# A change to a kernel

A Trainium2 kernel in raw Bass. Each change is traced through the code before it is run; then its result is given, and at the end why.

## The inputs

From the reference program:

~~~python
kernel_name = 'mk_xattn_ffn_d2_seqx_r8_79aa1a'
~~~

The reference program's inputs, by name, type and shape:

~~~text
x: float32 [32, 128, 128]
ctx_1024: float32 [32, 128, 128]
mask_Bx1xSxS2_ik0: int32 [32, 1, 128, 128]
L0_xattn_Wqkv: float32 [384, 128]
L0_xattn_Wout: float32 [128, 128]
L0_xattn_b_out: float32 [128]
L0_xattn_Wgate: float32 [128, 128]
L0_xattn_b_gate: float32 [128]
L0_xattn_gamma: float32 [128]
L0_xattn_beta: float32 [128]
L0_ffn_wqkv: float32 [2, 128, 1536]
L0_ffn_q_scale: float32 [2, 64]
L0_ffn_k_scale: float32 [2, 64]
L0_ffn_wo: float32 [2, 512, 128]
L0_ffn_ln_g: float32 [2, 128]
L0_ffn_ln_b: float32 [2, 128]
L0_ffn_w1: float32 [2, 128, 682]
L0_ffn_b1: float32 [2, 682]
L0_ffn_w2: float32 [2, 341, 128]
L0_ffn_b2: float32 [2, 128]
L1_xattn_Wq: float32 [128, 128]
L1_xattn_bq: float32 [128]
L1_xattn_Wk: float32 [128, 128]
L1_xattn_bk: float32 [128]
L1_xattn_Wv: float32 [128, 128]
L1_xattn_bv: float32 [128]
L1_xattn_Wo: float32 [128, 128]
L1_xattn_bo: float32 [128]
L1_ffn_gate_w: float32 [128, 8]
L1_ffn_gate_b: float32 [8]
L1_ffn_sw1: float32 [128, 128]
L1_ffn_sb1: float32 [128]
L1_ffn_sw2: float32 [128, 128]
L1_ffn_sb2: float32 [128]
L1_ffn_w1: float32 [8, 128, 128]
L1_ffn_b1: float32 [8, 128]
L1_ffn_w2: float32 [8, 128, 128]
L1_ffn_b2: float32 [8, 128]
~~~

## The kernel

This version passes the check below. Parts that the changes do not touch are left out, as marked.

~~~python
from contextlib import ExitStack
import concourse.bass as bass
import numpy as np
from concourse import mybir
F32 = mybir.dt.float32
BF16 = mybir.dt.bfloat16
I32 = mybir.dt.int32
U32 = mybir.dt.uint32
ALU = mybir.AluOpType
ACT = mybir.ActivationFunctionType
AX = mybir.AxisListType
P = 128
NSEQ = 32
PAIRS = NSEQ // 2
GROUP = 4
STEPS = NSEQ // GROUP // 2
NH, ND = 16, 8
WH, WD = 8, 64
# ... lines 19 to 25 left out
CF = {}
# ... lines 27 to 32 left out
CB = {}
# ... lines 34 to 40 left out
class Chain:
    def __init__(self, eng, sem, step, per_step):
        self.eng, self.sem, self.base, self.per_step, self.n = eng, sem, step * per_step, per_step, 0
    def tag(self, ins):
        ins.then_inc(self.sem, 1)
        self.n += 1
    def wait(self):
        self.eng.wait_ge(self.sem, self.base + self.n)
    def end(self):
        assert self.n == self.per_step, (self.n, self.per_step)
def slot_head(slot):
    return 8 * (slot // 8) + 2 * (slot % 4) + slot % 8 // 4
def within(p, count):
    return not isinstance(p, int) or 0 <= p < count
def wait_of(eng, sem, p, per_step, k):
    if not isinstance(p, int) or p >= 0:
        eng.wait_ge(sem, p * per_step + k)
def run_steps(eng, step, count, ahead, behind):
    for it in range(-ahead, behind):
# ... lines 60 to 62 left out
    for it in range(count - ahead, count + behind):
        step(it)
def narrow_stage(nc, g, first):
    tag = "n1_" if first else "n2_"
    with ExitStack() as ctx:
        def sb(name, shape, dt):
            return ctx.enter_context(nc.sbuf_tensor(tag + name, shape, dt))
        def ps(name, shape, dt):
            return ctx.enter_context(nc.psum_tensor(tag + name, shape, dt))
# ... lines 72 to 75 left out
        x_all, z_all, ctx_all, cf, cb = g["x"], g["z"], g["ctx"], g["cf"], g["cb"]
        xn_all = z_all
        ident, identb = cf[:, CF["ident"]], cb[:, CB["ident"]]
# ... lines 79 to 88 left out
        z_in = [sb(f"z_in{u}", [P, 2, P], F32) for u in range(2)]
        xT = [sb(f"xT{u}", [P, 2, P], F32) for u in range(2)]
# ... lines 91 to 95 left out
        qT = [sb(f"qT{u}", [P, NH // 2, P], BF16) for u in range(2)]
        kT = [sb(f"kT{u}", [P, NH // 2, P], BF16) for u in range(2)]
        v_next = [sb(f"v_next{u}", [P, P], F32) for u in range(2)]
        vaug = [sb(f"vaug{u}", [P, NH, 32], F32) for u in range(2)]
        negmax = [sb(f"negmax{u}", [P, NH], F32) for u in range(2)]
        negrest = [sb(f"negrest{u}", [P, NH], F32) for u in range(2)]
        shift = [sb(f"shift{u}", [P, 2, NH], BF16) for u in range(2)]
        shiftT = [sb(f"shiftT{u}", [2 * NH, P], BF16) for u in range(2)]
        prob = [sb(f"prob{u}", [P, NH, P], F32) for u in range(2)]
        oT = [sb(f"oT{u}", [P, 4, P], F32) for u in range(2)]
        rsum = [sb(f"rsum{u}", [P, NH], F32) for u in range(2)]
        att = [sb(f"att{u}", [P, P], F32) for u in range(2)]
        attT = [sb(f"attT{u}", [P, P], F32) for u in range(2)]
        aoT = [sb(f"aoT{u}", [P, P], F32) for u in range(2)]
        gate = [sb(f"gate{u}", [P, P], F32) for u in range(2)]
# ... lines 111 to 116 left out
        front = [ps(f"front{u}", [P, 512], F32) for u in range(2)]
        tile = [ps(f"tile{u}", [P, 1024], F32) for u in range(2)]
        obank = [ps(f"obank{u}", [P, 512], F32) for u in range(2)]
        stats_ready, rstd_ready = sem("stats_ready"), sem("rstd_ready")
        z_ready, ctx_ready = sem("z_ready"), sem("ctx_ready")
        zT_ready, xT_ready, qkv_ready, v_ready = sem("zT_ready"), sem("xT_ready"), sem("qkv_ready"), sem("v_ready")
        rot_ready, split_ready, vaug_ready = sem("rot_ready"), sem("split_ready"), sem("vaug_ready")
        stackT_ready, qT_ready, kT_ready = sem("stackT_ready"), sem("qT_ready"), sem("kT_ready")
        scores_ready, max_done = sem("scores_ready"), sem("max_done")
        shift_ready, shiftT_psum, shiftT_ready = sem("shift_ready"), sem("shiftT_psum"), sem("shiftT_ready")
        shifted_ready, exp_done, pv_ready = sem("shifted_ready"), sem("exp_done"), sem("pv_ready")
        oT_ready, o_ready, att_ready = sem("oT_ready"), sem("o_ready"), sem("att_ready")
        attT_psum, attT_ready, ao_ready, aoT_ready = sem("attT_psum"), sem("attT_ready"), sem("ao_ready"), sem("aoT_ready")
        gate_psum, gate_ready, x_done = sem("gate_psum"), sem("gate_ready"), sem("x_done")
        ones_set = sem("ones_set")
        dve_norm, dve_rot, dve_shift, dve_out = sem("dve_norm"), sem("dve_rot"), sem("dve_shift"), sem("dve_out")
# ... lines 133 to 141 left out
        def _(dve):
# ... lines 143 to 165 left out
            def norm_again(p, ch):
# ... lines 167 to 170 left out
                wait_of(dve, zT_ready, p - 1, 2, 2)
                for u in range(2):
                    dve.tensor_scalar(z_in[u][:, 1, :], ctx_all[:, 2 * p + u, :], mv[:, u, 1, 0:1],
                                      rstd[:, 2 * u + 1:2 * u + 2], ALU.subtract,
                                      ALU.mult).then_inc(ctx_ready, 1)
# ... lines 176 to 185 left out
            def normed(p):
                dve.wait_ge(rstd_ready, p * NORMS + NORMS)
                wait_of(dve, zT_ready, p - 1, 2, 2)
                source = xn_all if first else x_all
                for u in range(2):
                    dve.tensor_scalar(z_in[u][:, 0, :], source[:, 2 * p + u, :], mv[:, u, 0, 0:1],
                                      rstd[:, 2 * u:2 * u + 1], ALU.subtract, ALU.mult).then_inc(z_ready, 1)
            def rotate(p, u, ch):
                if first and isinstance(p, int) and p == 0:
# ... lines 195 to 197 left out
                qk = front[u][:, 0:2 * P]
                if first:
# ... lines 200 to 203 left out
                        cf[:, CF["rope_s"]].rearrange("p (h t r) -> p h t r", t=2, r=4), ALU.mult))
                    ch.wait()
                    dve.tensor_tensor(rot[u][:, :], rot[u][:, :], rot_b[u][:, :], ALU.add).then_inc(rot_ready, 1)
                else:
                    ch.tag(dve.tensor_tensor(rot[u][:, :], qk, g["row_n2"][:, 0:2 * P], ALU.add))
                    ch.wait()
# ... lines 210 to 234 stand in the diff
                ch.tag(dve.reciprocal(rsum[u][:, :], o[:, :, ND]))
                ch.wait()
# ... lines 237 to 242 stand in the diff
                    if first:
                        xn = xn_all[:, 2 * p + u, :]
                        dve.wait_ge(gate_ready, p * 2 + u + 1)
                        ch.tag(dve.tensor_tensor(with_out[u][:, :], obank[u][:, 256:384], g["row_n1"][:, 0:P],
                                                 ALU.add))
                        ch.wait()
                        ch.tag(dve.tensor_tensor(mix[u][:, 0, :], with_out[u][:, :], xn, ALU.subtract))
                        ch.wait()
                        ch.tag(dve.scalar_tensor_tensor(out=mix[u][:, 1, :], in0=gate[u][:, :], scalar=1.0,
# ... lines 252 to 257 left out
                    else:
                        dve.wait_ge(ao_ready, p * 2 + u + 1)
                        ch.tag(dve.tensor_tensor(mix[u][:, 0, :], obank[u][:, P:2 * P], g["row_n2"][:, 3 * P:4 * P],
# ... lines 261 to 263 left out
            def z_norm_stats(p):
                ch = Chain(dve, dve_z, p, 1)
                dve.wait_ge(x_done, p * 2 + 2)
                settle(dve, g["passed"])
                for u in range(2):
                    last = dve.bn_stats(z_stats[:, u, :], x_all[:, 2 * p + u, :])
                ch.tag(last)
                ch.wait()
                settle(dve, g["passed"])
                for u in range(2):
                    last = dve.bn_aggr(z_mv[:, u, :], z_stats[:, u, :])
                last.then_inc(z_stats_ready, 1)
                ch.end()
            def z_normed(p):
                dve.wait_ge(z_rstd_ready, p + 1)
                for u in range(2):
                    dve.tensor_scalar(z_all[:, 2 * p + u, :], x_all[:, 2 * p + u, :], z_mv[:, u, 0:1],
                                      z_rstd[:, u:u + 1], ALU.subtract, ALU.mult)
            def step(it):
                norm, project, attend, after = it + 2, it + 1, it, it - 1
# ... lines 284 to 319 stand in the diff
            run_steps(dve, step, PAIRS, 2, 2)
        @block.gpsimd
        def _(pool):
            if first:
                pool.memset(g["ones_row"][:, :], 1.0).then_inc(g["set_up"], 1)
                pool.memset(g["minus_half"][:, :], -0.5).then_inc(g["set_up"], 1)
# ... lines 326 to 337 left out
            def inverse_deviation(p, n, ch):
                pool.wait_ge(stats_ready, p * NORMS + n + 1)
                settle(pool, g["passed"])
                of = slice(0, 2 if first else 1)
# ... lines 342 to 345 left out
            def split(p, u, ch):
                wait_of(pool, stackT_ready, p - 1, 2, u + 1)
# ... lines 348 to 381 left out
            def step(it):
                norm, project = it + 2, it + 1
                if within(it, PAIRS):
                    for u in range(2):
                        pool.wait_ge(v_ready, it * 2 + u + 1)
                        wait_of(pool, pv_ready, it - 1, 2, u + 1)
                        settle(pool, g["passed"])
                        by_head = lambda ap: ap.rearrange("p (h r) -> p h r", r=ND)
                        if first:
# ... lines 391 to 394 left out
                if within(norm, PAIRS):
                    ch_norm = Chain(pool, pool_norm, norm, NORMS)
                    inverse_deviation(norm, 0, ch_norm)
                if within(project, PAIRS):
                    ch_split = Chain(pool, pool_split, project, 8)
                    split(project, 0, ch_split)
                if within(norm, PAIRS) and first:
                    inverse_deviation(norm, 1, ch_norm)
                if within(project, PAIRS):
                    split(project, 1, ch_split)
                    ch_split.end()
                if within(it - 1, PAIRS):
                    z_inverse_deviation(it - 1)
                if within(norm, PAIRS):
                    ch_norm.end()
            run_steps(pool, step, PAIRS, 2, 1)
        @block.scalar
        def _(act):
            if first:
                act.wait_ge(g["tables_loaded"], g["tables_count"])
            def take_values(p, u):
# ... lines 416 to 471 stand in the diff
            if first:
                pe.wait_ge(g["tables_loaded"], g["tables_count"])
                pe.wait_ge(g["set_up"], 3)
            def stack_pair(u, h):
                rows = slice(SLOT * (h % 2), SLOT * (h % 2) + SLOT)
# ... lines 477 to 483 stand in the diff
                        last = pe.transpose(into[:, pair * P:(pair + 1) * P],
                                            stack[u][:, which, 2 * pair:2 * pair + 2, :]
                                            .rearrange("p h s -> p (h s)"), identb)
                last.then_inc(stackT_ready, 1)
            def transpose_inputs(p, u):
                pe.wait_ge(z_ready, p * 2 + u + 1)
                pe.wait_ge(ctx_ready, p * 2 + u + 1)
                wait_of(pe, rot_ready, p - 1, 2, u + 1)
                pe.transpose(front[u][:, 0:P], z_in[u][:, 0, :], ident)
                pe.transpose(front[u][:, P:2 * P], z_in[u][:, 1, :], ident).then_inc(zT_ready, 1)
            def project_inputs(p, u):
                pe.wait_ge(xT_ready, p * 2 + u + 1)
                for which, at in ((0, 0), (1, P), (1, 2 * P)):
                    last = pe.matmul(front[u][:, at:at + P], xT[u][:, which, :], wqkv[:, at:at + P], start=True,
                                     stop=True)
                last.then_inc(qkv_ready, 1)
            def scores(p, u, c):
                if c == 0:
# ... lines 502 to 508 stand in the diff
                                  heads(g["neg_mask"][:, 2 * p + u, :]), start=True, stop=False,
                                  skip_group_check=True)
                for j in range(8):
                    slot = 4 * (j % 2) + j // 2
                    q, k = stack_pair(u, slot_head(8 * c + slot))
                    last = pe.matmul(tile[u][:, P * slot:P * (slot + 1)], q, k, start=first, stop=True,
                                     skip_group_check=True)
                last.then_inc(scores_ready, 1)
            def shifted_scores(p, u, c):
# ... lines 518 to 524 stand in the diff
                        for t in range(3):
                            pe.matmul(bank, identb, heads(bias3[:, t, :]), start=(t == 0), stop=False,
                                      skip_group_check=True)
                    else:
                        pe.matmul(bank, identb, heads(g["neg_maskT"][:, 2 * p + u, :]), start=True, stop=False,
                                  skip_group_check=True)
                for j in range(8):
                    slot = 4 * (j % 2) + j // 2
                    q, k = stack_pair(u, slot_head(8 * c + slot))
                    pe.matmul(tile[u][:, P * slot:P * (slot + 1)], k, q, start=False, stop=False,
                              skip_group_check=True)
                for slot in range(8):
                    last = pe.matmul(tile[u][:, P * slot:P * (slot + 1)], pick[:, 8 * c + slot, :],
                                     shiftT[u][:, :], start=False, stop=True, skip_group_check=True)
                last.then_inc(shifted_ready, 1)
            def values(p, u, c):
                if c == 0:
# ... lines 542 to 548 stand in the diff
                    last = pe.matmul(obank[u][row:row + 32, P * (h // 4):P * (h // 4) + P], vaug[u][:, h, :],
                                     prob[u][:, slot, :], start=True, stop=True)
                return last
            def turn_back(p, u):
                pe.wait_ge(oT_ready, p * 2 + u + 1)
                for n in range(4):
                    last = pe.transpose(obank[u][:, n * P:(n + 1) * P], oT[u][:, n, :], ident)
                last.then_inc(o_ready, 1)
            def transpose_attended(p, u):
                pe.wait_ge(att_ready, p * 2 + u + 1)
                pe.transpose(obank[u][:, 0:P], att[u][:, :], ident).then_inc(attT_psum, 1)
            def project_attended(p, u):
                pe.wait_ge(attT_ready, p * 2 + u + 1)
                if first:
                    pe.matmul(obank[u][:, 2 * P:3 * P], attT[u][:, :], wout, start=True, stop=True)
                    pe.matmul(obank[u][:, P:2 * P], wout, attT[u][:, :], start=True,
                              stop=True).then_inc(ao_ready, 1)
                else:
                    pe.matmul(obank[u][:, P:2 * P], attT[u][:, :], wout, start=True,
                              stop=True).then_inc(ao_ready, 1)
            def project_gate(p, u):
                pe.wait_ge(aoT_ready, p * 2 + u + 1)
                pe.matmul(obank[u][:, 384:512], g["ones_row"][0:1, :], g["row_n1"][0:1, P:2 * P], start=True,
# ... lines 572 to 622 stand in the diff
def mask_stage(nc, g):
    N = 2 * GROUP
    with ExitStack() as ctx:
        row_max = ctx.enter_context(nc.sbuf_tensor("mk_row_max", [P, NSEQ], F32))
        mask = ctx.enter_context(nc.sbuf_tensor("mk_mask", [P, NSEQ, P], I32))
        turned = [ctx.enter_context(nc.psum_tensor(f"mk_turned{k}", [P, 512], F32)) for k in range(NSEQ // N)]
# ... lines 629 to 640 left out
        def _(dve):
# ... lines 642 to 645 left out
            for k, seqs in enumerate(parts):
                dve.wait_ge(neg_mask_ready, k + 1)
                dve.tensor_reduce(row_max[:, seqs], g["neg_mask"][:, seqs, :], AX.X, ALU.max).then_inc(
                    row_max_ready, 1)
            dve.wait_ge(row_max_ready, NSEQ // N)
            dve.tensor_scalar(g["q_scale"][:, :, 0], row_max[:, :], 0.0, float(ND) ** -0.5, ALU.is_equal, ALU.mult)
# ... lines 652 to 677 left out
def wide_stage(nc, g, layer, s, glu):
    with ExitStack() as ctx:
        def sb(name, shape, dt):
            return ctx.enter_context(nc.sbuf_tensor("w_" + name, shape, dt))
        def ps(name, shape, dt):
            return ctx.enter_context(nc.psum_tensor("w_" + name, shape, dt))
        z_all, cf, cb = g["z"], g["cf"], g["cb"]
        ident, identb = cf[:, CF["ident"]], cb[:, CB["ident"]]
# ... lines 686 to 702 left out
        negmax = [sb(f"negmax{u}", [P, WH], F32) for u in range(2)]
        prob = [sb(f"prob{u}", [P, WH, P], F32) for u in range(2)]
# ... lines 705 to 707 left out
        attT = [sb(f"attT{u}", [P, 4, P], F32) for u in range(2)]
# ... lines 709 to 711 left out
        obank = ps("obank", [P, 512], F32)
        block = ctx.enter_context(nc.Block())
        n0 = layer * PAIRS
        def wait(eng, name, p, per_step, k):
            if not isinstance(p, int) or p >= 0:
                eng.wait_ge(s[name], (n0 + p) * per_step + k)
# ... lines 718 to 724 left out
        def _(dve):
# ... lines 726 to 758 left out
            def row_max(p, u):
                wait(dve, "scores_ready", p, 2, u + 1)
                dve.tensor_reduce(negmax[u][:, :], tile[u][:, :].rearrange("p (h k) -> p h k", h=WH), AX.X,
                                  ALU.max, negate=True).then_inc(s["max_ready"], 1)
            def divide(p, u):
                for half in range(2):
                    slots = slice(4 * half, 4 * half + 4)
                    wait(dve, "exp_done", p, 4, 2 * u + half + 1)
                    dve.reciprocal(inv_sum[u][:, slots], row_sum[u][:, slots]).then_inc(s["inv_sum_ready"], 1)
                    wait(dve, "inv_sum_ready", p, 4, 2 * u + half + 1)
                    dve.tensor_tensor(prob[u][:, slots, :], prob[u][:, slots, :],
                                      inv_sum[u][:, slots].unsqueeze(2).broadcast_to([P, 4, P]),
                                      ALU.mult).then_inc(s["prob_ready"], 1)
# ... lines 772 to 775 left out
            def add_to_z(p, u):
                wait(dve, "out_ready", p, 2, u + 1)
                zb = z_all[:, 2 * p + u, :]
                dve.tensor_tensor(zb, zb, obank[:, 0:P], ALU.add).then_inc(s["z_done"], 1)
            def step(it):
                project, after = it + 1, it - 1
                is_now, is_next, is_last = within(it, PAIRS), within(project, PAIRS), within(after, PAIRS)
# ... lines 783 to 811 left out
        def _(pool):
# ... lines 813 to 824 left out
            def take_values(p, u):
                wait(pool, "v_ready", p, 2, u + 1)
                wait(pool, "pv_ready", p - 1, 2, u + 1)
                settle(pool, g["passed"])
                pool.tensor_scalar(value[u][:, :, :].rearrange("p h r -> p (h r)"), v_next[u][:, :], 1.0, 0.0,
                                   ALU.mult, ALU.add).then_inc(s["v_taken"], 1)
# ... lines 831 to 837 left out
            def step(it):
# ... lines 839 to 841 left out
                is_now, is_next = within(it, PAIRS), within(project, PAIRS)
# ... lines 843 to 857 left out
        def _(act):
            act.wait_ge(s["edge_ready"], 2 * layer + 2)
            settle(act, g["passed"])
            def copy_z(p, u):
                act.activation(zc[u][:, :], z_all[:, 2 * p + u, :], ACT.Copy).then_inc(s["zc_ready"], 1)
            def shift_tokens(p, u):
                wait(act, "zT_ready", p, 1, 1)
                at = P * u
                act.activation(hT[u][0:WD, :], v_bank[0:WD, at:at + P], ACT.Copy)
                act.activation(hT[u][WD:P, 1:P], v_bank[WD:P, at:at + P - 1], ACT.Copy).then_inc(s["hT_ready"], 1)
            def take_qk(p, u):
                wait(act, "qk_ready", p, 2, u + 1)
                wait(act, "rot_ready", p - 1, 2, u + 1)
                act.activation(raw[u][:, :], qk_bank[:, :], ACT.Copy).then_inc(s["raw_ready"], 1)
                act.activation(square[u][:, :], qk_bank[:, :], ACT.Square).then_inc(s["square_ready"], 1)
            def take_v(p, u):
                wait(act, "v_psum", p, 2, u + 1)
                wait(act, "v_taken", p - 1, 2, u + 1)
                act.activation(v_next[u][:, :], v_bank[:, :], ACT.Copy).then_inc(s["v_ready"], 1)
            def take_qkT(p, u):
                wait(act, "qkT_psum", p, 2, u + 1)
                act.activation(qkT[u][:, :, :].rearrange("p h k -> p (h k)"), tile[u][:, :],
                               ACT.Copy).then_inc(s["qkT_ready"], 1)
            def exponentials(p, u, half):
                wait(act, "max_ready", p, 2, u + 1)
                for slot in range(4 * half, 4 * half + 4):
                    last = act.activation(prob[u][:, slot, :], tile[u][:, slot * P:(slot + 1) * P], ACT.Exp,
                                          bias=negmax[u][:, slot:slot + 1], accum_out=row_sum[u][:, slot:slot + 1])
                last.then_inc(s["exp_done"], 1)
            def take_second_probT(p):
                wait(act, "probT_psum", p, 2, 2)
                act.activation(probT[1][:, :, :].rearrange("p h q -> p (h q)"), tile[1][:, :], ACT.Copy).then_inc(
                    s["second_probT_ready"], 1)
            def take_attT(p, u):
                wait(act, "pv_ready", p, 2, u + 1)
                act.activation(attT[u][:, :, :].rearrange("p c q -> p (c q)"), obank[:, :],
                               ACT.Copy).then_inc(s["attT_ready"], 1)
            def step(it):
                project, after = it + 1, it - 1
                is_now, is_next, is_last = within(it, PAIRS), within(project, PAIRS), within(after, PAIRS)
# ... lines 898 to 930 left out
        def _(pe):
# ... lines 932 to 934 left out
            def transpose_z(p):
# ... lines 936 to 939 left out
                last.then_inc(s["zT_ready"], 1)
# ... lines 941 to 959 left out
            def scores(p, u):
                wait(pe, "qkT_ready", p, 2, u + 1)
                for half in range(2):
                    bank = tile[u][:, 512 * half:512 * half + 512]
                    pe.matmul(bank, identb, band.unsqueeze(1).broadcast_to([P, 4, P]), start=True, stop=False,
                              skip_group_check=True)
                for j in range(8):
                    slot = 4 * (j % 2) + j // 2
                    h = slot_head(slot)
                    rows = slice(WD * (h % 2), WD * (h % 2) + WD)
                    last = pe.matmul(tile[u][:, P * slot:P * (slot + 1)], qkT[u][rows, h // 2, :],
                                     qkT[u][rows, WH // 2 + h // 2, :], start=False, stop=True,
                                     skip_group_check=True)
                last.then_inc(s["scores_ready"], 1)
# ... lines 974 to 979 left out
            def times_values(p, u):
# ... lines 981 to 990 left out
                last.then_inc(s["pv_ready"], 1)
            def project_attended(p, u):
                wait(pe, "attT_ready", p, 2, u + 1)
                for c in range(4):
                    last = pe.matmul(obank[:, 0:P], attT[u][:, c, :], wo[:, c, :], start=(c == 0), stop=(c == 3))
                last.then_inc(s["out_ready"], 1)
            def step(it):
                project, after = it + 1, it - 1
                is_now, is_next, is_last = within(it, PAIRS), within(project, PAIRS), within(after, PAIRS)
# ... lines 1000 to 1044 left out
    sp.dma_start(g["before"][1:P, seqs, :], g["z"][0:P - 1, seqs, WD:P]).then_inc(sem, 16)
def glu_stage(nc, g, layer, s, wide):
    with ExitStack() as ctx:
        def sb(name, shape, dt):
            return ctx.enter_context(nc.sbuf_tensor("m_" + name, shape, dt))
        def ps(name, shape, dt):
            return ctx.enter_context(nc.psum_tensor("m_" + name, shape, dt))
        z_all, cf = g["z"], g["cf"]
        ident = cf[:, CF["ident"]]
        N = GROUP * P
        LAST = CHUNKS[2][1]
        w1, w2, b1, ln, before = g["glu_w1"], g["glu_w2"], g["glu_b1"], g["glu_ln"], g["before"]
# ... lines 1057 to 1065 left out
        gate = [ps(f"gate{i}", [P, N], F32) for i in range(2)]
# ... lines 1067 to 1070 left out
        def wait(eng, name, p, per_step, k):
            if not isinstance(p, int) or p >= 0:
                eng.wait_ge(s[name], (n0 + p) * per_step + k)
# ... lines 1074 to 1081 left out
        def _(dve):
# ... lines 1083 to 1130 left out
            def step(it):
                norm, after = it + 1, it - 1
                is_now, is_next, is_last = within(it, STEPS), within(norm, STEPS), within(after, STEPS)
# ... lines 1134 to 1178 left out
        def _(act):
            act.wait_ge(s["b1_loaded"], 96 * layer + 96)
            settle(act, g["passed"])
            def step(it):
                for i in range(6):
                    c, rows = i % 3, CHUNKS[i % 3][1]
                    wait(act, "gate_ready", it, 6, i + 1)
                    chunk_before(act, "gated_ready", it, i)
                    act.activation(gel[i % 2][0:rows, :], gate[i % 2][0:rows, :], ACT.Gelu,
                                   bias=b1[0:rows, 1, c:c + 1]).then_inc(s["gel_ready"], 1)
# ... lines 1189 to 1192 left out
        def _(pe):
# ... lines 1194 to 1199 left out
            def project_chunk(p, i):
# ... lines 1201 to 1205 left out
                pe.matmul(gate[i % 2][0:rows, :], w1[:, HID + at:HID + at + rows], hT[u][:, :], start=True,
                          stop=True).then_inc(s["gate_ready"], 1)
# ... lines 1208 to 1221 left out
            def step(it):
                norm, after = it + 1, it - 1
                is_now, is_next, is_last = within(it, STEPS), within(norm, STEPS), within(after, STEPS)
# ... lines 1225 to 1240 left out
def expert_stage(nc, g, out):
    with ExitStack() as ctx:
        def sb(name, shape, dt):
            return ctx.enter_context(nc.sbuf_tensor("x_" + name, shape, dt))
        def ps(name, shape, dt):
            return ctx.enter_context(nc.psum_tensor("x_" + name, shape, dt))
        def sem(name):
            return ctx.enter_context(nc.semaphore("x_" + name))
        x_all, z_all, cf = g["x"], g["z"], g["cf"]
        ident, iota = cf[:, CF["ident"]], cf[:, CF["iota"]]
        N = GROUP * P
        E, ALL = EXPERTS, EXPERTS + 1
        TILES = NSEQ // GROUP
        HALF = NSEQ // 2
# ... lines 1255 to 1263 left out
        prob = [sb(f"prob{k}", [P, HALF, E], F32) for k in range(2)]
# ... lines 1265 to 1276 left out
        turn_ready, zT_ready, logits_ready, logits_read = (sem("turn_ready"), sem("zT_ready"), sem("logits_ready"),
# ... lines 1278 to 1285 left out
        def _(dve):
            ch = Chain(dve, routed, 0, 20)
            for half in range(2):
# ... lines 1289 to 1297 left out
                dve.tensor_tensor(less[half][:, :, :], logits[half][:, :, :], each(top[half][:, :]),
                                  ALU.subtract).then_inc(less_ready, 1)
# ... lines 1300 to 1325 left out
                dve.tensor_tensor(weight[:, HALF * half:HALF * (half + 1), 0:E], picked[half][:, :, :],
                                  prob[half][:, :, :], ALU.mult).then_inc(weight_ready, 1)
# ... lines 1328 to 1357 left out
        def _(act):
            for half in range(2):
                for i in range(TILES // 2 * half, TILES // 2 * (half + 1)):
                    act.wait_ge(turn_ready, i + 1)
                    act.activation(zT_all[:, GROUP * i:GROUP * (i + 1), :].rearrange("p n t -> p (n t)"),
                                   turn[i % 2][:, :], ACT.Copy).then_inc(zT_ready, 1)
            for half in range(2):
                act.wait_ge(less_ready, half + 1)
                act.activation(raised[half][:, :, :], less[half][:, :, :], ACT.Exp).then_inc(raised_ready, 1)
# ... lines 1367 to 1371 left out
            with act.Fori(0, TILES) as t:
                for e in range(ALL):
                    act.wait_ge(hid_ready, t * ALL + e + 1)
                    act.activation(hg[e % 3][:, :], hid[e % 3][:, :], ACT.Gelu,
                                   bias=b1[:, e:e + 1]).then_inc(hg_ready, 1)
# ... lines 1377 to 1432 left out
def program(nc, d, out):
    with ExitStack() as ctx:
        def sb(name, shape, dt=F32):
            return ctx.enter_context(nc.sbuf_tensor(name, shape, dt))
        def sem(name):
            return ctx.enter_context(nc.semaphore(name))
# ... lines 1439 to 1506 left out
def constants():
# ... lines 1508 to 1522 left out
    scale = base[None, :] ** ((t - P // 2) / f(32))[:, None]
# ... lines 1524 to 1564 left out
~~~

## The check

Each version is built for the chip and then run in the instruction-level simulator with its race detector on. The run must end, and the outputs must be finite and agree with the reference within bounds. A version can fail by a data race, a semaphore race, a deadlock, NaN or inf, wrong values, a read of memory that it has not written, or a refusal by the build. The simulator fills memory that was never written with NaN and refuses most reads of bytes that still belong to an earlier tile. The race detector takes semaphore waits and drains, with what follows from them, as order. Queue order serves between TensorE's matmuls and transposes, except in the row-tile case below; on another engine it does not order a compute instruction's write after an earlier compute instruction's read, whatever the distance. It also counts as data races, when nothing orders them, two engines on one PSUM bank and 32-partition quadrant, reads included; two matmuls from different row tiles of one tiling mode into one bank and quadrant; and two Pool instructions in which different Q7 cores both read or both write the same 16 partitions, the cores being counted from each operand's start partition. A wait on an engine's compute instruction covers its earlier compute instructions. Most reads of SBUF or PSUM bytes last written under another tensor's name are refused, padding included.

## Change 1, to the kernel above

~~~diff
--- before.py
+++ after.py
@@ -210,25 +210,18 @@
                     dve.tensor_scalar(rot[u][:, 0:P], rot[u][:, 0:P], g["q_scale"][:, 2 * p + u, :], None,
                                       ALU.mult).then_inc(rot_ready, 1)
             def row_max(p, c, u):
-                dve.wait_ge(scores_ready, p * 4 + 2 * c + u + 1)
+                dve.wait_ge(scores_ready, p * 4 + 2 * u + c + 1)
                 dve.tensor_reduce(negmax[u][:, 8 * c:8 * c + 8], tile[u][:, :].rearrange("p (h k) -> p h k", h=8),
                                   AX.X, ALU.max, negate=True).then_inc(max_done, 1)
-            def shifts(p):
-                ch = Chain(dve, dve_shift, p, 4)
-                dve.wait_ge(max_done, p * 4 + 4)
-                for u in range(2):
-                    ch.tag(dve.tensor_copy(shift[u][:, 0, :], negmax[u][:, :]))
-                ch.wait()
-                for u in range(2):
-                    ch.tag(dve.tensor_tensor(negrest[u][:, :], negmax[u][:, :], shift[u][:, 0, :], ALU.subtract))
-                ch.wait()
-                for u in range(2):
-                    dve.tensor_copy(shift[u][:, 1, :], negrest[u][:, :]).then_inc(shift_ready, 1)
-                for u in range(2):
-                    dve.wait_ge(shiftT_psum, p * 2 + u + 1)
-                    dve.tensor_copy(shiftT[u][:, :],
-                                    tile[u][0:2 * NH, 0:64].bitcast(BF16)).then_inc(shiftT_ready, 1)
-                ch.end()
+            def shifts(p, u, ch):
+                dve.wait_ge(max_done, p * 4 + 2 * u + 2)
+                ch.tag(dve.tensor_copy(shift[u][:, 0, :], negmax[u][:, :]))
+                ch.wait()
+                ch.tag(dve.tensor_tensor(negrest[u][:, :], negmax[u][:, :], shift[u][:, 0, :], ALU.subtract))
+                ch.wait()
+                dve.tensor_copy(shift[u][:, 1, :], negrest[u][:, :]).then_inc(shift_ready, 1)
+                dve.wait_ge(shiftT_psum, p * 2 + u + 1)
+                dve.tensor_copy(shiftT[u][:, :], tile[u][0:2 * NH, 0:64].bitcast(BF16)).then_inc(shiftT_ready, 1)
             def divide(p, u, ch):
                 dve.wait_ge(o_ready, p * 2 + u + 1)
                 o = obank[u][:, :].rearrange("p (h r) -> p h r", r=32)
@@ -237,6 +230,10 @@
                 dve.tensor_tensor(att[u][:, :].rearrange("p (h r) -> p h r", r=ND), o[:, :, 0:ND],
                                   rsum[u][:, :].unsqueeze(2).broadcast_to([P, NH, ND]),
                                   ALU.mult).then_inc(att_ready, 1)
+            def take_qT(p, u):
+                dve.wait_ge(stackT_ready, p * 2 + u + 1)
+                dve.tensor_copy(qT[u][:, :, :].rearrange("p h q -> p (h q)"),
+                                tile[u][:, 0:512].bitcast(BF16)).then_inc(qT_ready, 1)
             def add_to_x(p, ch):
                 for u in range(2):
                     xb = x_all[:, 2 * p + u, :]
@@ -284,36 +281,41 @@
                 if within(norm, PAIRS):
                     ch_norm = Chain(dve, dve_norm, norm, 4 if first else 3)
                     norm_stats(norm, ch_norm)
-                if within(attend, PAIRS):
-                    for u in range(2):
-                        dve.wait_ge(stackT_ready, attend * 2 + u + 1)
-                        dve.tensor_copy(qT[u][:, :, :].rearrange("p h q -> p (h q)"),
-                                        tile[u][:, 0:512].bitcast(BF16)).then_inc(qT_ready, 1)
-                if within(after, PAIRS):
+                is_now, is_next, is_last = within(attend, PAIRS), within(project, PAIRS), within(after, PAIRS)
+                if is_now:
+                    ch_shift = Chain(dve, dve_shift, attend, 4)
+                    take_qT(attend, 0)
+                if is_last:
                     ch_out = Chain(dve, dve_out, after, 10 if first else 4)
-                for u in range(2):
-                    if within(attend, PAIRS):
-                        row_max(attend, 0, u)
-                    if within(after, PAIRS):
-                        divide(after, u, ch_out)
-                if within(project, PAIRS):
+                    divide(after, 0, ch_out)
+                if is_now:
+                    row_max(attend, 0, 0)
+                    take_qT(attend, 1)
+                    row_max(attend, 1, 0)
+                    shifts(attend, 0, ch_shift)
+                if is_last:
+                    divide(after, 1, ch_out)
+                if is_now:
+                    row_max(attend, 0, 1)
+                if is_next:
                     ch_rot = Chain(dve, dve_rot, project, 4 if first else 2)
                     rotate(project, 0, ch_rot)
-                if within(attend, PAIRS):
-                    for u in range(2):
-                        row_max(attend, 1, u)
-                    shifts(attend)
-                if within(project, PAIRS):
+                if is_now:
+                    row_max(attend, 1, 1)
+                    shifts(attend, 1, ch_shift)
+                    ch_shift.end()
+                if is_last:
+                    add_to_x(after, ch_out)
+                    ch_out.end()
+                if is_next:
                     rotate(project, 1, ch_rot)
                     ch_rot.end()
                 if within(it - 2, PAIRS):
                     z_normed(it - 2)
+                if is_last:
+                    z_norm_stats(after)
                 if within(norm, PAIRS) and first:
                     norm_again(norm, ch_norm)
-                if within(after, PAIRS):
-                    add_to_x(after, ch_out)
-                    ch_out.end()
-                    z_norm_stats(after)
                 if within(norm, PAIRS):
                     normed(norm)
                     ch_norm.end()
@@ -416,56 +418,76 @@
                 act.wait_ge(qkv_ready, p * 2 + u + 1)
                 wait_of(act, vaug_ready, p - 1, 2, u + 1)
                 act.activation(v_next[u][:, :], front[u][:, 2 * P:3 * P], ACT.Copy).then_inc(v_ready, 1)
+            def take_kT(p, u):
+                act.wait_ge(stackT_ready, p * 2 + u + 1)
+                act.activation(kT[u][:, :, :].rearrange("p h k -> p (h k)"), tile[u][:, 512:1024].bitcast(BF16),
+                               ACT.Copy).then_inc(kT_ready, 1)
+            def take_inputs(p, u):
+                act.wait_ge(zT_ready, p * 2 + u + 1)
+                zT = front[u][:, 0:2 * P]
+                out = xT[u][:, :, :].rearrange("p s t -> p (s t)")
+                if first:
+                    act.activation(out, zT, ACT.Identity, scale=g["cols"][:, 0:1],
+                                   bias=g["cols"][:, 1:2]).then_inc(xT_ready, 1)
+                else:
+                    act.activation(out, zT, ACT.Copy).then_inc(xT_ready, 1)
+            def copy_context(p):
+                wait_of(act, zT_ready, p - 1, 2, 2)
+                for u in range(2):
+                    act.activation(z_in[u][:, 1, :], ctx_all[:, 2 * p + u, :], ACT.Copy).then_inc(ctx_ready, 1)
+            def take_attT(p, u):
+                act.wait_ge(attT_psum, p * 2 + u + 1)
+                act.activation(attT[u][:, :], obank[u][:, 0:P], ACT.Copy).then_inc(attT_ready, 1)
+            def take_aoT(p, u):
+                act.wait_ge(ao_ready, p * 2 + u + 1)
+                act.activation(aoT[u][:, :], obank[u][:, P:2 * P], ACT.Identity,
+                               bias=g["cols"][:, 2:3]).then_inc(aoT_ready, 1)
+            def half_tanh(p, u):
+                act.wait_ge(gate_psum, p * 2 + u + 1)
+                act.activation(gate[u][:, :], obank[u][:, 384:512], ACT.Tanh, scale=0.5).then_inc(gate_ready, 1)
+            def exponentials(p, u, c):
+                act.wait_ge(shifted_ready, p * 4 + 2 * u + c + 1)
+                act.activation(prob[u][:, 8 * c:8 * c + 8, :].rearrange("p h q -> p (h q)"), tile[u][:, :],
+                               ACT.Exp).then_inc(exp_done, 1)
+            def take_oT(p, u):
+                act.wait_ge(pv_ready, p * 2 + u + 1)
+                act.activation(oT[u][:, :, :].rearrange("p g q -> p (g q)"), obank[u][:, :],
+                               ACT.Copy).then_inc(oT_ready, 1)
             def step(it):
                 norm, project, after = it + 2, it + 1, it - 1
-                if within(it, PAIRS):
-                    for u in range(2):
-                        act.wait_ge(stackT_ready, it * 2 + u + 1)
-                        act.activation(kT[u][:, :, :].rearrange("p h k -> p (h k)"),
-                                       tile[u][:, 512:1024].bitcast(BF16), ACT.Copy).then_inc(kT_ready, 1)
-                if within(project, PAIRS):
-                    for u in range(2):
-                        act.wait_ge(zT_ready, project * 2 + u + 1)
-                        zT = front[u][:, 0:2 * P]
-                        out = xT[u][:, :, :].rearrange("p s t -> p (s t)")
-                        if first:
-                            act.activation(out, zT, ACT.Identity, scale=g["cols"][:, 0:1],
-                                           bias=g["cols"][:, 1:2]).then_inc(xT_ready, 1)
-                        else:
-                            act.activation(out, zT, ACT.Copy).then_inc(xT_ready, 1)
+                is_now, is_next, is_last = within(it, PAIRS), within(project, PAIRS), within(after, PAIRS)
+                if is_now:
+                    take_kT(it, 0)
+                if is_next:
+                    take_inputs(project, 0)
+                    take_inputs(project, 1)
+                if is_now:
+                    take_kT(it, 1)
+                if is_next:
                     take_values(project, 0)
-                    if first:
-                        take_values(project, 1)
+                if is_last:
+                    take_attT(after, 0)
                 if within(norm, PAIRS) and not first:
-                    wait_of(act, zT_ready, norm - 1, 2, 2)
-                    for u in range(2):
-                        act.activation(z_in[u][:, 1, :], ctx_all[:, 2 * norm + u, :], ACT.Copy).then_inc(ctx_ready, 1)
-                if within(after, PAIRS):
-                    for u in range(2):
-                        act.wait_ge(attT_psum, after * 2 + u + 1)
-                        act.activation(attT[u][:, :], obank[u][:, 0:P], ACT.Copy).then_inc(attT_ready, 1)
-                if within(project, PAIRS) and not first:
+                    copy_context(norm)
+                if is_last and first:
+                    take_aoT(after, 0)
+                if is_last:
+                    take_attT(after, 1)
+                if is_now:
+                    exponentials(it, 0, 0)
+                if is_last and first:
+                    take_aoT(after, 1)
+                if is_next:
                     take_values(project, 1)
-                if within(after, PAIRS):
-                    if first:
-                        for u in range(2):
-                            act.wait_ge(ao_ready, after * 2 + u + 1)
-                            act.activation(aoT[u][:, :], obank[u][:, P:2 * P], ACT.Identity,
-                                           bias=g["cols"][:, 2:3]).then_inc(aoT_ready, 1)
-                        for u in range(2):
-                            act.wait_ge(gate_psum, after * 2 + u + 1)
-                            act.activation(gate[u][:, :], obank[u][:, 384:512], ACT.Tanh,
-                                           scale=0.5).then_inc(gate_ready, 1)
-                if within(it, PAIRS):
-                    for c in range(2):
-                        for u in range(2):
-                            act.wait_ge(shifted_ready, it * 4 + 2 * c + u + 1)
-                            act.activation(prob[u][:, 8 * c:8 * c + 8, :].rearrange("p h q -> p (h q)"),
-                                           tile[u][:, :], ACT.Exp).then_inc(exp_done, 1)
-                    for u in range(2):
-                        act.wait_ge(pv_ready, it * 2 + u + 1)
-                        act.activation(oT[u][:, :, :].rearrange("p g q -> p (g q)"), obank[u][:, :],
-                                       ACT.Copy).then_inc(oT_ready, 1)
+                if is_last and first:
+                    half_tanh(after, 0)
+                    half_tanh(after, 1)
+                if is_now:
+                    exponentials(it, 0, 1)
+                    exponentials(it, 1, 0)
+                    take_oT(it, 0)
+                    exponentials(it, 1, 1)
+                    take_oT(it, 1)
             run_steps(act, step, PAIRS, 2, 1)
         @block.tensor
         def _(pe):
@@ -477,7 +499,7 @@
                 return qT[u][rows, h // 2, :], kT[u][rows, h // 2, :]
             def transpose_stack(p, u):
                 pe.wait_ge(split_ready, p * 2 + u + 1)
-                wait_of(pe, exp_done, p - 1, 4, 2 + u + 1)
+                wait_of(pe, exp_done, p - 1, 4, 2 * u + 2)
                 for which in range(2):
                     into = tile[u][:, 512 * which:512 * which + 512].bitcast(BF16)
                     for pair in range(NH // 2):
@@ -502,7 +524,7 @@
                     pe.wait_ge(qT_ready, p * 2 + u + 1)
                     pe.wait_ge(kT_ready, p * 2 + u + 1)
                 else:
-                    pe.wait_ge(max_done, p * 4 + u + 1)
+                    pe.wait_ge(max_done, p * 4 + 2 * u + 1)
                 for half in range(2):
                     if not first:
                         pe.matmul(tile[u][:, 512 * half:512 * half + 512], identb,
@@ -518,7 +540,7 @@
                 if c == 0:
                     pe.wait_ge(shiftT_ready, p * 2 + u + 1)
                 else:
-                    pe.wait_ge(exp_done, p * 4 + u + 1)
+                    pe.wait_ge(exp_done, p * 4 + 2 * u + 1)
                 for half in range(2):
                     bank = tile[u][:, 512 * half:512 * half + 512]
                     if first:
@@ -542,7 +564,7 @@
                     pe.wait_ge(vaug_ready, p * 2 + u + 1)
                     wait_of(pe, x_done, p - 1, 2, u + 1)
                 else:
-                    pe.wait_ge(exp_done, p * 4 + 2 + u + 1)
+                    pe.wait_ge(exp_done, p * 4 + 2 * u + 2)
                 for h in range(8 * c, 8 * c + 8):
                     row = 32 * (h % 4)
                     slot = 8 * c + 4 * (h % 2) + h % 8 // 2
@@ -572,51 +594,56 @@
                           stop=False)
                 pe.matmul(obank[u][:, 384:512], aoT[u][:, :], w[:, 4 * P:5 * P], start=False,
                           stop=True).then_inc(gate_psum, 1)
+            def transpose_shifts(p, u):
+                pe.wait_ge(shift_ready, p * 2 + u + 1)
+                pe.transpose(tile[u][0:2 * NH, 0:64].bitcast(BF16),
+                             shift[u][:, :, :].rearrange("p t h -> p (t h)"), identb).then_inc(shiftT_psum, 1)
             def step(it):
                 project, after = it + 1, it - 1
                 is_now, is_next, is_last = within(it, PAIRS), within(project, PAIRS), within(after, PAIRS)
                 if is_now:
-                    for u in range(2):
-                        transpose_stack(it, u)
-                if is_next:
-                    for u in range(2):
-                        transpose_inputs(project, u)
-                for u in range(2):
-                    if is_last:
-                        turn_back(after, u)
-                    if is_now:
-                        scores(it, u, 0)
+                    transpose_stack(it, 0)
+                if is_next:
+                    transpose_inputs(project, 0)
+                    transpose_inputs(project, 1)
+                if is_last:
+                    turn_back(after, 0)
+                if is_now:
+                    scores(it, 0, 0)
+                    transpose_stack(it, 1)
+                if is_last:
+                    turn_back(after, 1)
+                    transpose_attended(after, 0)
+                if is_now:
+                    scores(it, 0, 1)
+                    scores(it, 1, 0)
                 if is_next:
                     project_inputs(project, 0)
-                if is_now:
-                    scores(it, 0, 1)
-                if is_next and first:
+                if is_last:
+                    project_attended(after, 0)
+                if is_now:
+                    transpose_shifts(it, 0)
+                    shifted_scores(it, 0, 0)
+                if is_last:
+                    transpose_attended(after, 1)
+                if is_now:
+                    scores(it, 1, 1)
+                if is_last:
+                    project_attended(after, 1)
+                if is_next:
                     project_inputs(project, 1)
-                if is_now:
-                    scores(it, 1, 1)
-                if is_last:
-                    for u in range(2):
-                        transpose_attended(after, u)
-                if is_next and not first:
-                    project_inputs(project, 1)
-                if is_last:
-                    for u in range(2):
-                        project_attended(after, u)
                 if is_last and first:
-                    for u in range(2):
-                        project_gate(after, u)
-                if is_now:
-                    for u in range(2):
-                        pe.wait_ge(shift_ready, it * 2 + u + 1)
-                        pe.transpose(tile[u][0:2 * NH, 0:64].bitcast(BF16),
-                                     shift[u][:, :, :].rearrange("p t h -> p (t h)"), identb).then_inc(shiftT_psum, 1)
-                    for u in range(2):
-                        shifted_scores(it, u, 0)
-                    for u in range(2):
-                        shifted_scores(it, u, 1)
-                        values(it, u, 0)
-                    for u in range(2):
-                        values(it, u, 1).then_inc(pv_ready, 1)
+                    project_gate(after, 0)
+                    project_gate(after, 1)
+                if is_now:
+                    shifted_scores(it, 0, 1)
+                    transpose_shifts(it, 1)
+                    values(it, 0, 0)
+                    shifted_scores(it, 1, 0)
+                    values(it, 0, 1).then_inc(pv_ready, 1)
+                    shifted_scores(it, 1, 1)
+                    values(it, 1, 0)
+                    values(it, 1, 1).then_inc(pv_ready, 1)
             run_steps(pe, step, PAIRS, 2, 1)
     nc.clear_and_free_semaphores(used)
     nc.all_engine_barrier()
~~~

### Trace

1. Hunks in order.
   - DVE `row_max`: the `scores_ready` index becomes `2*u+c`. `shifts` is split per `u`, with `max_done`, `shift_ready`, `shiftT_psum`, `shiftT_ready` and `dve_shift`.
   - DVE `take_qT`: same copy, now a function.
   - DVE `step`: new order, including `rotate(project, 1)`, `z_normed`, `z_norm_stats` and `norm_again`.
   - ACT: functions for the old bodies. The exp order becomes u-major, `take_values(project, 1)` moves, and `take_oT(it, 0)` precedes the last exp.
   - PE: waits on `exp_done` and `max_done` are re-indexed, `transpose_shifts` is split out, and the step order is new.

2. Do the new counts match the increment order? PE issues scores (u,c) = (0,0), (0,1), (1,0), (1,1), so `scores_ready` is 4p+1..4p+4, equal to `2*u+c+1`. DVE's row_max order is (c0,u0), (c1,u0), (c0,u1), (c1,u1), so `max_done` is also 2u+c+1. `scores(.,u,1)` waits 4p+2u+1, which is that u's c=0 maximum. `shifts` waits 4p+2u+2, both maxima of u. For p=0, 7 and 15 the bases are 0, 28 and 60, with the same offsets.

3. The exp side: PE issues shifted (0,0), (0,1), (1,0), (1,1), and ACT's `exponentials` follow that order. `shifted_scores(.,u,1)` waits `exp_done` 4p+2u+1. `values(.,u,1)` waits 4p+2u+2. `values(.,u,0)` has no exp wait of its own, but `shifted_scores(it, u, 1)` precedes it on PE and has waited 2u+1. `transpose_stack(p,u)` waits 4(p-1)+2u+2, the last read of `tile[u]`. Matches.

4. Chains. `dve_shift`: two tags per u give 1,2 and then 3,4; `end()` finds 4. `dve_out`: divide 0, divide 1, then add_to_x, still 10 or 4. `dve_rot` is unchanged in count. `ch_shift` and `ch_out` are created under the same conditions that use them, at it=0 and at it=16.

5. Can a middle step, it=7 in the first stage, deadlock? Take PE in order.
   - stack(7,0) and inputs(8) need only previous-step work from DVE and Pool. `turn_back(6,0)` needs `oT_ready` from ACT's previous step.
   - `scores(7,0,0)` needs qT0 (DVE, early) and kT0 (ACT, first). stack(7,1) and `turn_back(6,1)` follow. `transpose_attended(6,0)` needs divide 0, which needs only `turn_back(6,0)`.
   - `scores(7,0,1)` needs max 1, and DVE reaches `row_max(7,0,0)` right after divide 0. `scores(7,1,0)` needs qT1 and kT1, both of which follow stack(7,1).
   - `project_inputs(8,0)` needs xT. `project_attended(6,0)` needs `take_attT(6,0)`, behind `take_values(8,0)`, whose `qkv_ready` has just been given.
   - `transpose_shifts(7,0)` needs DVE's f-and-g work: `row_max(7,1,0)`, then `shifts`. DVE then waits for `shiftT_psum`, which this transpose gives.

6. Continuing. `transpose_attended(6,1)` needs divide 1, which follows shifts 0 on DVE. `scores(7,1,1)` needs max 3, `row_max(7,0,1)`, directly after divide 1. DVE's `rotate(8,0)` needs projected inputs already issued. `project_attended(6,1)` needs attT1; ACT reaches it after aoT0, and ao 0 is issued. The gates need aoT1; ACT passes `exponentials(7,0,0)` first, whose shifted scores precede on PE. `shifted_scores(7,0,1)` needs exp 1, given. `transpose_shifts(7,1)` needs shifts 1, whose row_max needs `scores(7,1,1)`, issued. `values(7,0,0)` waits `x_done` of pair 6. DVE's add_to_x follows shifts 1, which that transpose has released, and its `gate_ready` comes from ACT after `take_values(8,1)`, with `project_inputs(8,1)` already issued. No cycle.

7. The tail: ACT's exp(7,1,0) needs shifted (1,0), issued before `values(7,0,1)`, which needs only exp 2. `take_oT(7,0)` needs `pv_ready` 15, issued before shifted (1,1). That one needs exp 3, already past. Then exp 4, `values(7,1,1)` and `take_oT(7,1)`. The order closes.

8. Pool: `inverse_deviation(norm, 1)` sits between the two splits and needs `norm_again`, now after add_to_x and rotate 1. Does either need that Pool output? add_to_x needs gates; rotate 1 needs projections and values. `take_values` waits `vaug_ready` of pair 7, at the head of Pool's step. None is behind the Pool wait. `z_normed(it-2)` needs Pool's previous step.

9. Tile PSUM: the shift transpose writes `tile[u]` after `shift_ready`, hence after both maxima. `shifted_scores` c=0 waits `shiftT_ready`, after DVE's read. The next write, c=1, follows ACT's exp. `tile[0]` and `tile[1]` are separate tensors of two banks each. Even heads (rows 0) go to slots 0–3 and odd heads to slots 4–7, so the two row tiles keep separate banks.

10. Obank PSUM: `transpose_attended` waits `att_ready` after DVE's read. `project_attended` waits ACT's attT read, the gate waits the aoT read, and DVE's add waits `gate_ready`. `values` waits `x_done`. In the second stage the add waits `ao_ready` and nothing writes until `x_done`. Clean per u.

11. Front PSUM: `take_values(project, 1)` is later. Does next step's `transpose_inputs` overwrite it? For it≥1, stack(it,0) waits `exp_done` 4(it-1)+2, an ACT increment after that take. At it=0 that wait is skipped; `rot_ready` of pair 0 remains. Whether `rotate` waits `v_ready` lies in lines 195–197, which are left out. The same bank is read by ACT and DVE, so that ordering was already needed before this change. The printed change removes no wait there.

12. Same-engine write after read on DVE: `shift[u][:,0]` and `negrest` are protected by chain waits and by `shiftT_psum`. `z_normed` now runs directly before `z_norm_stats`; does the write of `z_mv` race with its reads? `settle(dve, g["passed"])` stands before both bn_stats and bn_aggr, and a chain wait between them. Pool rewrites `z_rstd` only after `z_stats_ready`, incremented after those. `z_normed` writes pair it-2 of `z_all`, while add_to_x reads pair it-1 and `norm_again` uses pair it+2: disjoint.

13. SBUF reuse across engines: `qT`/`kT` are rewritten after `stackT_ready` of the next pair, later on PE than the shifted scores. The Trainium skill's PSUM page says matmuls start and complete in program order, so that holds. `prob[u]` is rewritten after ACT's `take_oT` of the last pair. `oT[u]` is rewritten after `pv_ready`, past `turn_back`. `shiftT[u]` is rewritten after the next `shiftT_psum`.

14. Edges: at it=-1 only inputs and projections run, and at it=16 only the divides, attended products, gates and adds; steps 5–6 without the current pair have no new dependency. The riskiest access is `z_norm_stats` rewriting `z_mv` right after `z_normed`, closed by the chain wait. The unseen rotate waits leave a small doubt. The forecast is a pass.

Verdict before the run: it passes the check (chance of passing: 86 in 100).

### Result

The version passed the check.

## Why change 1 passed

A near version deadlocked:

~~~text
DeadlockException: Deadlock detected!
simulate(): machine quiescent with 53 timeline(s) still parked — deadlock:
  core 0 I-1175: parked on SemWait { wait: SyncWait { sync_type: semaphore, id: 179, ant_name: Some("n1_shifted_ready"), wait_mode: sem_ge_reg, wait_value: None, wait_reg: Some("Activation_tmp_1172") }, receive_overhead_ns: 8 }
  core 0 I-1713: parked on SemWait { wait: SyncWait { sync_type: semaphore, id: 191, ant_name: Some("n1_x_done"), wait_mode: sem_ge_reg, wait_value: None, wait_reg: Some("PE_tmp_1561") }, receive_overhead_ns: 29 }
[cut]
~~~

From that version to this one:

~~~diff
--- before.py
+++ after.py
@@ -638,6 +638,6 @@
                 if is_now:
                     shifted_scores(it, 0, 1)
+                    transpose_shifts(it, 1)
                     values(it, 0, 0)
-                    transpose_shifts(it, 1)
                     shifted_scores(it, 1, 0)
                     values(it, 0, 1).then_inc(pv_ready, 1)
~~~

The place most easily broken is PE's order `transpose_shifts(it, 1)` before `values(it, 0, 0)`.

`values(it, 0, 0)` executes `wait_of(pe, x_done, p - 1, 2, u + 1)`. That increment comes from DVE's `add_to_x(after, ch_out)`, which stands after `shifts(attend, 1, ch_shift)`. Those shifts stop at `dve.wait_ge(shiftT_psum, p * 2 + u + 1)`, met only by PE's `transpose_shifts(it, 1)`.

Here PE issues the transpose first, so DVE can pass to `add_to_x` and increment `x_done`. `transpose_shifts(it, 1)` itself waits for `shift_ready`, which DVE gives after the second sequence's maxima; their scores are already issued.

The near version swaps the two lines. PE then waits for `x_done`, DVE for `shiftT_psum`, and neither moves. Its message shows `n1_x_done` parked with a PE register, and `n1_shifted_ready` with an Activation register. The latter is likely `exponentials(it, 1, 0)`, waiting for `shifted_scores(it, 1, 0)`, which PE never reaches. DVE's entry is not in the printed part; its place follows from the code.

The deciding rule comes from the code, confirmed by the message: an in-order stream cannot wait on work that needs its own later instruction.

On a chip. No chip run of this version is shown, and a pass in the simulator leaves that open.

The trace in hindsight. The forecast was right. Step 6 decided it: it names the `x_done` wait, says `add_to_x` follows the second shifts, and finds the transpose already issued. The near run confirms that this order matters.

Step 14 is false in "at it=-1 only inputs and projections run": DVE also runs `norm_stats(1, ...)`, `rotate(0, ...)` and `normed(1)`, and Pool runs `split(0, ...)`. Its list for it=16 is also short: PE runs `turn_back(15, u)`, and DVE runs `z_normed(14)` and `z_norm_stats(15)`. Step 5 is false in "need only previous-step work from DVE and Pool": `transpose_stack(7, 0)` also waits for `exp_done`, which ACT gives in its previous step. The verdict is unaffected.

Step 11's case at it=0 rests on left-out `rotate` lines. The pass settles that doubt for the simulator.

To carry over. When per-sequence work is interleaved across engines, follow each blocking wait through the other engine's program order. Check that no increment it needs depends on an instruction standing later in the waiting engine's own stream.
